# A change to a kernel

A Trainium2 kernel in Tile for eight cores. Each change is traced through the code before it is run; then its result is given, and at the end why.

## The inputs

From the reference program:

~~~python
kernel_name = 'mk_seq_preln_d1_jaxref_r4_3eaa76'
~~~

The reference program's inputs, by name, type and shape, before any split over the cores:

~~~text
L0_attn_x: bfloat16 [8, 1024, 256]
L0_attn_Win0: bfloat16 [768, 256]
L0_attn_bin0: bfloat16 [768]
L0_attn_Wout0: bfloat16 [256, 256]
L0_attn_bout0: bfloat16 [256]
L0_attn_Win1: bfloat16 [768, 256]
L0_attn_bin1: bfloat16 [768]
L0_attn_Wout1: bfloat16 [256, 256]
L0_attn_bout1: bfloat16 [256]
L0_attn_Win2: bfloat16 [768, 256]
L0_attn_bin2: bfloat16 [768]
L0_attn_Wout2: bfloat16 [256, 256]
L0_attn_bout2: bfloat16 [256]
L0_ffn_routing_W: bfloat16 [8, 256]
L0_ffn_expert_bias: bfloat16 [8]
L0_ffn_sW1: bfloat16 [256, 128]
L0_ffn_sb1: bfloat16 [128]
L0_ffn_sW2: bfloat16 [128, 256]
L0_ffn_sb2: bfloat16 [256]
L0_ffn_rW1: bfloat16 [8, 256, 128]
L0_ffn_rb1: bfloat16 [8, 128]
L0_ffn_rW2: bfloat16 [8, 128, 256]
L0_ffn_rb2: bfloat16 [8, 256]
~~~

## The kernel

This version passes the check below.

~~~python
import concourse.bass as bass
import concourse.tile as tile
from concourse import mybir
from concourse.masks import make_identity
DT = mybir.dt
BF, F16, F32, FR = DT.bfloat16, DT.float16, DT.float32, DT.float32r
A = mybir.AluOpType
AF = mybir.ActivationFunctionType
AX = mybir.AxisListType
SCALE = 1.0 / (32.0 ** 0.5)
EPS = 1e-5
def input_shard_spec():
    return {"L0_attn_x": (("core_a", "core_b", "hbm"), None, None)}
class Level:
    pass
def kernel(tc, ins, outs):
    nc = tc.nc
    x = ins["L0_attn_x"]
    out = outs[0]
    every = nc.dram_tensor("every_rows", [8, 8, 128, 256], BF)
    from contextlib import ExitStack
    es = ExitStack()
    with es:
        cst = es.enter_context(tc.tile_pool(name="cst", bufs=1))
        wrk = es.enter_context(tc.tile_pool(name="wrk", bufs=2))
        ldes = ExitStack()
        pmm = es.enter_context(tc.tile_pool(name="pmm", bufs=2, space=bass.MemoryType.PSUM))
        pS = es.enter_context(tc.tile_pool(name="pS", bufs=2, space=bass.MemoryType.PSUM))
        pA = es.enter_context(tc.tile_pool(name="pA", bufs=1, space=bass.MemoryType.PSUM))
        ld = ldes.enter_context(tc.tile_pool(name="ld", bufs=1))
        def mmt(shape, dt=F32):
            return pmm.tile(shape, dt, tag="mm", name="mm")
        nc.scalar.preload_act_table_set("natural_log_exp_and_others")
        xt = cst.tile([128, 8, 256], BF, name="xt")
        xr = x[0].rearrange("(t p) d -> p t d", p=128)
        nc.sync.dma_start(out=xt[:, 0:4], in_=xr[:, 0:4])
        wn = []
        for l in range(3):
            w = ld.tile([128, 6, 256], BF, name=f"wn{l}")
            (nc.scalar if l == 0 else nc.sync).dma_start(
                out=w[:], in_=ins[f"L0_attn_Win{l}"][:, :].rearrange("(n p) m -> p n m", p=128))
            wo = ld.tile([128, 2, 256], BF, name=f"won{l}")
            nc.sync.dma_start(
                out=wo[:], in_=ins[f"L0_attn_Wout{l}"][:, :].rearrange("(n p) m -> p n m", p=128))
            wn.append((w, wo))
        brow = ld.tile([33, 128], BF, name="brow")
        for l in range(3):
            nc.sync.dma_start(out=brow[6 * l:6 * l + 6], in_=ins[f"L0_attn_bin{l}"][:].rearrange("(r c) -> r c", c=128))
            nc.sync.dma_start(out=brow[18 + 2 * l:20 + 2 * l], in_=ins[f"L0_attn_bout{l}"][:].rearrange("(r c) -> r c", c=128))
        nc.sync.dma_start(out=brow[24:25], in_=ins["L0_ffn_sb1"][:].rearrange("(r c) -> r c", c=128))
        nc.sync.dma_start(out=brow[25:33], in_=ins["L0_ffn_rb1"][:, :])
        bo2row = cst.tile([1, 256], BF, name="bo2row")
        nc.sync.dma_start(out=bo2row[:], in_=ins["L0_attn_bout2"][:].rearrange("(r c) -> r c", r=1))
        nc.sync.dma_start(out=xt[:, 4:8], in_=xr[:, 4:8])
        w1 = cst.tile([128, 9, 2, 128], BF, name="w1")
        nc.sync.dma_start(out=w1[:, 0], in_=ins["L0_ffn_sW1"][:, :].rearrange("(m p) h -> p m h", p=128))
        nc.sync.dma_start(out=w1[:, 1:9], in_=ins["L0_ffn_rW1"][:, :, :].rearrange("e (m p) h -> p e m h", p=128))
        w2 = cst.tile([128, 9, 256], BF, name="w2")
        nc.sync.dma_start(out=w2[:, 0], in_=ins["L0_ffn_sW2"][:, :])
        nc.sync.dma_start(out=w2[:, 1:9], in_=ins["L0_ffn_rW2"][:, :, :].rearrange("e h d -> h e d"))
        b2 = cst.tile([9, 256], BF, name="b2")
        nc.sync.dma_start(out=b2[0:8], in_=ins["L0_ffn_rb2"][:, :])
        nc.sync.dma_start(out=b2[8:9], in_=ins["L0_ffn_sb2"][:].rearrange("(r c) -> r c", r=1))
        rwn = ld.tile([8, 256], BF, name="rwn")
        nc.sync.dma_start(out=rwn[:], in_=ins["L0_ffn_routing_W"][:, :])
        ebb = cst.tile([128, 8], BF, name="ebb")
        nc.sync.dma_start(out=ebb[:], in_=ins["L0_ffn_expert_bias"][:].rearrange("(r c) -> r c", r=1).broadcast_to([128, 8]))
        idf = cst.tile([128, 128], F32, name="idf")
        make_identity(nc, idf[:])
        idb = cst.tile([128, 128], BF, name="idb")
        nc.vector.tensor_copy(idb[:], idf[:])
        ones_b = cst.tile([128, 128], BF, name="ones_b")
        nc.vector.memset(ones_b[:], 1.0)
        ones_f = cst.tile([128, 32], F32, name="ones_f")
        nc.vector.memset(ones_f[:], 1.0)
        ones_h = cst.tile([128, 32], F16, name="ones_h")
        nc.vector.memset(ones_h[:], 1.0)
        epst = cst.tile([128, 1], F32, name="epst")
        nc.vector.memset(epst[:], EPS)
        half = cst.tile([128, 8], F32, name="half")
        nc.vector.memset(half[:], 0.5)
        sel = cst.tile([8, 8, 128], BF, name="sel")
        nc.vector.tensor_copy(sel[:], idb[0:8, 0:8].unsqueeze(2).broadcast_to([8, 8, 128]))
        shp = []
        for g in range(2):
            s = cst.tile([128, 4, 4, 32], BF, name=f"shp{g}")
            nc.vector.memset(s[:], 0.0)
            shp.append(s)
        xTh = cst.tile([128, 2, 512], FR, tag="curh1", name="xTh")
        xTl = cst.tile([128, 2, 512], FR, tag="curl1", name="xTl")
        mv = cst.tile([128, 4, 2], F32, name="mv")
        for t in range(4):
            st = wrk.tile([128, 6], F32, name="st")
            nc.vector.bn_stats(st[:], xt[:, t])
            nc.vector.bn_aggr(mv[:, t], st[:])
        rstd = cst.tile([128, 4], F32, name="rstd")
        mh = cst.tile([128, 4], F32, name="mh")
        nc.vector.memset(mh[:], -0.5)
        ve = cst.tile([128, 4], F32, name="ve")
        nc.vector.tensor_scalar(ve[:], mv[:, :, 1], EPS, None, A.add)
        nc.gpsimd.tensor_tensor(rstd[:], ve[:], mh[:], A.pow)
        xn = ld.tile([128, 4, 256], F32, name="xn")
        for t in range(4):
            nc.vector.tensor_scalar(xn[:, t], xt[:, t], mv[:, t, 0:1], rstd[:, t:t + 1], A.subtract, A.mult)
        for m in range(2):
            ps = mmt([128, 512])
            for t in range(4):
                nc.tensor.transpose(ps[:, 128 * t:128 * t + 128], xn[:, t, 128 * m:128 * m + 128], idf[:])
            nc.scalar.copy(xTh[:, m], ps[:])
            nc.vector.tensor_tensor(xTl[:, m], ps[:], xTh[:, m].bitcast(F32), A.subtract)
        bT = cst.tile([128, 33], F32, name="bT")
        wT, woT, bo = [None] * 3, [None] * 3, [None] * 2
        psb = mmt([128, 64], BF)
        nc.tensor.transpose(psb[:, 0:33], brow[:], idb[0:33, 0:33])
        nc.vector.tensor_copy(bT[:], psb[:, 0:33])
        def prep_win(l):
            w, _ = wn[l]
            t_ = (ld if l == 0 else cst).tile([128, 2, 768], FR, name=f"wT{l}")
            wT[l] = t_
            def half(m):
                ps = mmt([128, 1024], BF)
                for n in range(6):
                    nc.tensor.transpose(ps[:, 128 * n:128 * n + 128], w[:, n, 128 * m:128 * m + 128], idb[:])
                (nc.vector.tensor_copy if m else nc.scalar.copy)(t_[:, m], ps[:, 0:768])
            return [lambda m=m: half(m) for m in range(2)]
        def prep_wout(l):
            _, wo = wn[l]
            to = cst.tile([128, 2, 256], FR, name=f"woT{l}")
            woT[l] = to
            def go():
                ps = mmt([128, 1024], BF)
                for m in range(2):
                    for n in range(2):
                        nc.tensor.transpose(ps[:, 256 * m + 128 * n:256 * m + 128 * n + 128],
                                            wo[:, n, 128 * m:128 * m + 128], idb[:])
                nc.vector.tensor_copy(to[:], ps[:, 0:512])
            def bias():
                bv = cst.tile([128, 2, 2], FR, name=f"bv{l}")
                nc.vector.tensor_copy(bv[:], bT[:, 6 * l + 4:6 * l + 6].unsqueeze(2).broadcast_to([128, 2, 2]))
                b_ = cst.tile([128, 2], F32, name=f"boe{l}")
                ps = mmt([128, 2, 2])
                for n in range(2):
                    for m in range(2):
                        nc.tensor.matmul(ps[:, n], lhsT=to[:, m, 128 * n:128 * n + 128], rhs=bv[:, m], start=m == 0, stop=m == 1)
                nc.vector.tensor_tensor(b_[:], ps[:, :, 0], bT[:, 18 + 2 * l:20 + 2 * l], A.add)
                bo[l] = b_
            def bias2():
                bv2 = ld.tile([128, 2, 128], FR, name="bv2")
                nc.vector.tensor_copy(bv2[:], bT[:, 16:18].unsqueeze(2).broadcast_to([128, 2, 128]))
                ps = mmt([128, 256])
                for m in range(2):
                    nc.tensor.matmul(ps[:], lhsT=bv2[:, m], rhs=to[:, m], start=m == 0, stop=False)
                nc.tensor.matmul(ps[:], lhsT=ones_b[0:1, :], rhs=bo2row[:], start=False, stop=True)
                nc.vector.tensor_copy(bo2[:], ps[:])
                psr = mmt([128, 64], BF)
                for m in range(2):
                    nc.tensor.transpose(psr[:, 8 * m:8 * m + 8], rwn[:, 128 * m:128 * m + 128], idb[0:8, 0:8])
                nc.vector.tensor_copy(rwT[:], psr[:, 0:16])
            return [go, bias if l < 2 else bias2]
        bo2 = cst.tile([128, 256], F32, name="bo2")
        rwT = cst.tile([128, 2, 8], BF, name="rwT")
        def split(hi, lo, ps, bias=None):
            if bias is None:
                nc.scalar.copy(hi, ps)
                nc.vector.tensor_tensor(lo, ps, hi.bitcast(F32), A.subtract)
            else:
                nc.scalar.activation(hi, ps, AF.Identity, bias=bias)
                nc.vector.scalar_tensor_tensor(lo, ps, bias, hi.bitcast(F32), A.add, A.subtract)
        geo = [
            dict(C=128, S=64, rows=512, blocks=[(0, 512)], vbase=[64 * c for c in range(7)], sb=[(0, 4), (4, 7)]),
            dict(C=256, S=192, rows=832, blocks=[(0, 512), (512, 320)],
                 vbase=[192 * c + 128 * t for c in range(4) for t in range(2)], sb=[(0, 2), (2, 4)]),
            dict(C=512, S=448, rows=960, blocks=[(0, 512), (512, 448)],
                 vbase=[448 * c + 128 * t for c in range(2) for t in range(4)], sb=[(0, 1), (1, 2)]),
        ]
        L = []
        for l in range(3):
            R = geo[l]["rows"]
            QK = F32 if l == 0 else FR
            nv = len(geo[l]["vbase"])
            d = dict(geo[l])
            d["qh"] = cst.tile([128, 2, R], QK, tag=f"qh{l % 2}", name="qh")
            d["kh"] = cst.tile([128, 2, R], QK, tag=f"kh{l % 2}", name="kh")
            if l:
                d["ql"] = cst.tile([128, 2, R], FR, tag=f"ql{l % 2}", name="ql")
                d["kl"] = cst.tile([128, 2, R], FR, tag=f"kl{l % 2}", name="kl")
            d["V"] = cst.tile([128, nv, 256], F32 if l == 0 else BF, tag=f"V{l % 2}", name="V")
            if l == 1:
                d["Vl"] = cst.tile([128, nv, 256], BF, tag="Vl", name="Vl")
            d["cur"] = (xTh, xTl) if l == 0 else tuple(
                cst.tile([128, 2, 1024], FR, tag=f"cur{x_}{l - 1}", name="cur") for x_ in "hl")
            L.append(d)
        def qkv_items(l, bi):
            d = L[l]
            b0, bn = d["blocks"][bi]
            curs = d["cur"]
            def qk(n):
                ps = mmt([128, 512])
                i = 0
                for cur in curs:
                    for m in range(2):
                        nc.tensor.matmul(ps[:, 0:bn], lhsT=wT[l][:, m, 128 * n:128 * n + 128],
                                         rhs=cur[:, m, b0:b0 + bn], start=i == 0, stop=i == 3)
                        i += 1
                g = n % 2
                bias = bT[:, 6 * l + n:6 * l + n + 1] if n < 2 else None
                nm = "q" if n < 2 else "k"
                hi = d[nm + "h"][:, g, b0:b0 + bn]
                if l == 0:
                    if bias is not None:
                        nc.vector.tensor_scalar(hi, ps[:, 0:bn], bias, None, A.add)
                    else:
                        nc.scalar.copy(hi, ps[:, 0:bn])
                else:
                    split(hi, d[nm + "l"][:, g, b0:b0 + bn], ps[:, 0:bn], bias)
            def vv(vis):
                ps = mmt([128, 2, 256])
                for x_, vi in enumerate(vis):
                    vb = d["vbase"][vi]
                    i = 0
                    for cur in curs:
                        for m in range(2):
                            nc.tensor.matmul(ps[:, x_], lhsT=cur[:, m, vb:vb + 128], rhs=wT[l][:, m, 512:768],
                                             start=i == 0, stop=i == 3)
                            i += 1
                nn = len(vis)
                vs = d["V"][:, vis[0]:vis[0] + nn]
                nc.scalar.copy(vs, ps[:, 0:nn])
                if l == 1:
                    nc.vector.tensor_tensor(d["Vl"][:, vis[0]:vis[0] + nn], ps[:, 0:nn], vs, A.subtract)
            vl = [vi for vi, vb in enumerate(d["vbase"]) if (vb + 128 <= b0 + bn) and (bi == 0 or vb + 128 > b0)]
            its = [lambda n=n: qk(n) for n in (0, 2, 1, 3)]
            for i in range(0, len(vl), 2):
                its.append(lambda v=vl[i:i + 2]: vv(v))
            return its
        units = [(l, s, g) for l in range(3) for s in range(2) for g in range(2)]
        US = {}
        def ugeo(u):
            l, s, g = u
            d = L[l]
            c0, c1 = d["sb"][s]
            chs = list(range(c0, c1))
            return l, s, g, d, chs, d["C"], d["S"], len(chs) * d["C"], d["C"] // 128
        def p1_items(u):
            l, s, g, d, chs, C, S, W, nkt = ugeo(u)
            st = US[u] = {}
            qh, kh = d["qh"], d["kh"]
            c0 = chs[0]
            if l == 0:
                us = [[(c - c0, 128 * (c - c0), S * c, S * c) for c in chs]]
            elif l == 1:
                us = [[(2 * (c - c0) + t, 256 * t, S * c + 128 * t, S * c) for t in range(2)] for c in chs]
            else:
                us = [[(t, 0, S * c0 + 128 * t, S * c0)] for t in range(4)]
            def go(un, p):
                if "mx" not in st:
                    st["mx"] = wrk.tile([128, 4, 4], F32, name="mx")
                tiles = [mmt([128, 512]) for _ in range(2)]
                for ui, (qt, col, q0, k0) in enumerate(un):
                    for hh in range(2):
                        r = slice(64 * p + 32 * hh, 64 * p + 32 * hh + 32)
                        nc.tensor.matmul(tiles[hh][:, col:col + C], lhsT=qh[r, g, q0:q0 + 128],
                                         rhs=kh[r, g, k0:k0 + C], start=ui == 0, stop=ui == len(un) - 1)
                q0 = un[0][0]
                for hh in range(2):
                    nc.vector.tensor_reduce(
                        st["mx"][:, q0:q0 + len(un), 2 * p + hh],
                        tiles[hh][:, 0:len(un) * C].rearrange("q (t k) -> q t k", k=C),
                        axis=AX.X, op=A.max, negate=True)
            return [lambda un=un, p=p: go(un, p) for un in us for p in range(2)]
        def shift(u):
            l, s, g, d, chs, C, S, W, nkt = ugeo(u)
            st = US[u]
            nqt = W // 128
            sh, mx = shp[g], st["mx"]
            nc.vector.tensor_copy(sh[:, 0:nqt, :, 0], mx[:, 0:nqt])
            nc.vector.tensor_tensor(sh[:, 0:nqt, :, 1], mx[:, 0:nqt], sh[:, 0:nqt, :, 0], A.subtract)
            pt = mmt([128, 512], BF)
            for t in range(nqt):
                nc.tensor.transpose(pt[:, 128 * t:128 * t + 128], sh[:, t].rearrange("p h r -> p (h r)"), idb[:])
            shT = st["shT"] = wrk.tile([128, 512], BF, name="shT")
            nc.vector.tensor_copy(shT[:, 0:W], pt[:, 0:W])
        def p2(u, kt, p):
            l, s, g, d, chs, C, S, W, nkt = ugeo(u)
            st = US[u]
            if p == 0:
                st["P", kt] = wrk.tile([128, 4, 512], [F32, F16, BF][l], tag="P", name="P")
            P = st["P", kt]
            ps = pS.tile([128, 2, 512], F32, tag="S", name="S2")
            terms = [(d["kh"], d["qh"])] if l == 0 else [(d["kh"], d["qh"]), (d["kh"], d["ql"]), (d["kl"], d["qh"])]
            for ti, (ka, qa) in enumerate(terms):
                for ci, c in enumerate(chs):
                    for hh in range(2):
                        r = slice(64 * p + 32 * hh, 64 * p + 32 * hh + 32)
                        nc.tensor.matmul(ps[:, hh, C * ci:C * ci + C],
                                         lhsT=ka[r, g, S * c + 128 * kt:S * c + 128 * kt + 128],
                                         rhs=qa[r, g, S * c:S * c + C],
                                         start=ti == 0 and ci == 0, stop=False)
            for hh in range(2):
                r = slice(64 * p + 32 * hh, 64 * p + 32 * hh + 32)
                nc.tensor.matmul(ps[:, hh, 0:W], lhsT=ones_b[r, :], rhs=st["shT"][r, 0:W], start=False, stop=True)
            nc.scalar.activation(P[:, 2 * p:2 * p + 2, 0:W], ps[:, :, 0:W], AF.Exp, scale=SCALE)
        def pv(u, kt):
            l, s, g, d, chs, C, S, W, nkt = ugeo(u)
            st = US[u]
            if kt == 0:
                st["aO"] = pA.tile([128, 512], F32, tag="aO", name="aO")
                st["aS"] = pA.tile([128, 512], F32, tag="aS", name="aS")
            aO, aS, P = st["aO"], st["aS"], st["P", kt]
            ones = [ones_f, ones_h, ones_b][l]
            for j in range(4):
                nc.tensor.matmul(aS[32 * j:32 * j + 32, 0:W], lhsT=ones[:, 0:32], rhs=P[:, j, 0:W],
                                 start=kt == 0, stop=kt == nkt - 1, tile_position=(0, 32 * j))
            vs = [d["V"], d["Vl"]] if l == 1 else [d["V"]]
            for vi_, Vx in enumerate(vs):
                for ci, c in enumerate(chs):
                    for j in range(4):
                        nc.tensor.matmul(aO[32 * j:32 * j + 32, C * ci:C * ci + C],
                                         lhsT=Vx[:, (c * nkt + kt), 128 * g + 32 * j:128 * g + 32 * j + 32],
                                         rhs=P[:, j, C * ci:C * ci + C],
                                         start=kt == 0 and vi_ == 0 and ci == 0,
                                         stop=kt == nkt - 1 and vi_ == len(vs) - 1 and ci == len(chs) - 1,
                                         tile_position=(0, 32 * j))
            if kt == nkt - 1:
                rinv = wrk.tile([128, 512], F32, name="rinv", bufs=1)
                nc.scalar.activation(rinv[:, 0:W], aS[:, 0:W], AF.Ln)
                nc.scalar.activation(rinv[:, 0:W], rinv[:, 0:W], AF.Exp, scale=-1.0)
                oh = wrk.tile([128, 512], FR, tag=f"oh{g}", name="oh", bufs=1)
                if l < 2:
                    of = wrk.tile([128, 512], F32, name="of", bufs=1)
                    ol = wrk.tile([128, 512], FR, tag=f"ol{g}", name="ol", bufs=1)
                    nc.vector.tensor_tensor(of[:, 0:W], aO[:, 0:W], rinv[:, 0:W], A.mult)
                    nc.gpsimd.tensor_copy(oh[:, 0:W], of[:, 0:W])
                    nc.gpsimd.tensor_tensor(ol[:, 0:W], of[:, 0:W], oh[:, 0:W].bitcast(F32), A.subtract)
                    st["O"] = (oh, ol)
                else:
                    nc.vector.tensor_tensor(oh[:, 0:W], aO[:, 0:W], rinv[:, 0:W], A.mult)
                    st["O"] = (oh,)
        def outproj_items(l, s):
            W = ugeo((l, s, 0))[7]
            nh, nl = L[l + 1]["cur"]
            def go(n):
                On = [US[l, s, g]["O"] for g in range(2)]
                ps = mmt([128, 512])
                i = 0
                for ti in range(2):
                    for m in range(2):
                        nc.tensor.matmul(ps[:, 0:W], lhsT=woT[l][:, m, 128 * n:128 * n + 128],
                                         rhs=On[m][ti][:, 0:W], start=i == 0, stop=i == 3)
                        i += 1
                o0 = 512 * s
                split(nh[:, n, o0:o0 + W], nl[:, n, o0:o0 + W], ps[:, 0:W], bo[l][:, n:n + 1])
            return [lambda n=n: go(n) for n in range(2)]
        FS = {}
        def ffn1(si, t):
            if t == 0:
                FS["x1"] = ffn.tile([128, 4, 256], F32, name="x1", bufs=1)
                FS["hT"] = ffn.tile([128, 2, 512], BF, name="hT")
                FS["cT"] = ffn.tile([9, 512], BF, name="cT")
            x1, hT, cT = FS["x1"], FS["hT"], FS["cT"]
            On = [US[2, si, g]["O"] for g in range(2)]
            ps = mmt([128, 256])
            for m in range(2):
                nc.tensor.matmul(ps[:], lhsT=On[m][0][:, 128 * t:128 * t + 128], rhs=woT[2][:, m],
                                 start=m == 0, stop=m == 1)
            xb = ffn.tile([128, 256], F32, name="xb")
            nc.gpsimd.tensor_tensor(xb[:], xt[:, 4 * si + t], bo2[:], A.add)
            nc.vector.tensor_tensor(x1[:, t], ps[:], xb[:], A.add)
            st = ffn.tile([128, 6], F32, name="st2")
            m2 = ffn.tile([128, 2], F32, name="m2")
            nc.vector.bn_stats(st[:], x1[:, t])
            nc.vector.bn_aggr(m2[:], st[:])
            r2 = ffn.tile([128, 1], F32, name="r2")
            nc.scalar.activation(r2[:], m2[:, 1:2], AF.Ln, bias=epst[:])
            nc.scalar.activation(r2[:], r2[:], AF.Exp, scale=-0.5)
            hb = ffn.tile([128, 256], BF, name="hb")
            nc.vector.tensor_scalar(hb[:], x1[:, t], m2[:, 0:1], r2[:], A.subtract, A.mult)
            FS["hb", t] = hb
        def ffn2(si, t):
            x1, hT, cT, hb = FS["x1"], FS["hT"], FS["cT"], FS["hb", t]
            pt = mmt([128, 512], BF)
            for m in range(2):
                nc.tensor.transpose(pt[:, 128 * m:128 * m + 128], hb[:, 128 * m:128 * m + 128], idb[:])
            nc.vector.tensor_copy(hT[:, :, 128 * t:128 * t + 128], pt[:, 0:256].rearrange("p (m c) -> p m c", m=2))
            lg = mmt([128, 8])
            for m in range(2):
                nc.tensor.matmul(lg[:], lhsT=hT[:, m, 128 * t:128 * t + 128], rhs=rwT[:, m], start=m == 0, stop=m == 1)
            lo_ = ffn.tile([128, 8], F32, name="lo_")
            nc.vector.tensor_tensor(lo_[:], lg[:], ebb[:], A.add)
            top = ffn.tile([128, 8], F32, name="top")
            nc.vector.max(top[:], lo_[:])
            ab = ffn.tile([128, 8], F32, name="ab")
            nc.scalar.activation(ab[:], lo_[:], AF.Abs)
            nc.scalar.activation(ab[:], ab[:], AF.Exp, scale=-1.0)
            nc.scalar.activation(ab[:], ab[:], AF.Ln, bias=1.0)
            sp = ffn.tile([128, 8], F32, name="sp")
            nc.vector.scalar_tensor_tensor(sp[:], lo_[:], 0.0, ab[:], A.max, A.add)
            sq = ffn.tile([128, 8], F32, name="sq")
            nc.gpsimd.tensor_tensor(sq[:], sp[:], half[:], A.pow)
            cc = ffn.tile([128, 16], BF, name="cc")
            nc.vector.memset(cc[:, 8:16], 1.0)
            nc.vector.scalar_tensor_tensor(cc[:, 0:8], lo_[:], top[:, 1:2], sq[:], A.is_ge, A.mult)
            FS["cc", t] = cc
        def ffn3(si, t):
            pc = mmt([128, 128], BF)
            nc.tensor.transpose(pc[0:9, :], FS["cc", t][:, 0:9], idb[:])
            nc.vector.tensor_copy(FS["cT"][:, 128 * t:128 * t + 128], pc[0:9, :])
        def ffnH(e):
            hT, cT = FS["hT"], FS["cT"]
            if e == 0:
                FS["H"] = ffn.tile([128, 9, 512], BF, name="H", bufs=1)
            H = FS["H"]
            ps = mmt([128, 512])
            for m in range(2):
                nc.tensor.matmul(ps[:], lhsT=w1[:, e, m], rhs=hT[:, m], start=m == 0, stop=m == 1)
            nc.scalar.activation(H[:, e], ps[:], AF.Silu, bias=bT[:, 24 + e:25 + e])
        def ffnC(e):
            H, cT = FS["H"], FS["cT"]
            pb = mmt([128, 512])
            nc.tensor.matmul(pb[:], lhsT=sel[:, e - 1], rhs=cT[0:8, :], start=True, stop=True)
            nc.vector.tensor_tensor(H[:, e], pb[:], H[:, e], A.mult)
        def ffny(si, t):
            if t == 0:
                FS["yo"] = ffn.tile([128, 4, 256], BF, name="yo")
            yo, H, x1 = FS["yo"], FS["H"], FS["x1"]
            ps = mmt([128, 256])
            ts_ = slice(128 * t, 128 * t + 128)
            nc.tensor.matmul(ps[:], lhsT=FS["cT"][:, ts_], rhs=b2[:], start=True, stop=False)
            for e in range(9):
                nc.tensor.matmul(ps[:], lhsT=H[:, e, ts_], rhs=w2[:, e], start=False, stop=e == 8)
            nc.vector.tensor_tensor(yo[:, t], ps[:], x1[:, t], A.add)
            pc_ = 4 * si + t
            inc = cc_.remote_dma_broadcast_einops(every[pc_], yo[:, t], remote_sem=cc_.sems[pc_], repeat="R p f -> S R p f")
            cc_.wait_inc(cc_.sems[pc_], inc, acquire=[every[pc_]])
            nc.sync.dma_start(out=out[:, 128 * pc_:128 * pc_ + 128, :], in_=every[pc_])
        def ffn_items(si):
            its = []
            for t in range(4):
                its.append(lambda t=t: ffn1(si, t))
                if t:
                    its.append(lambda t=t - 1: ffn2(si, t))
                if t > 1:
                    its.append(lambda t=t - 2: ffn3(si, t))
            its.append(lambda: ffn2(si, 3))
            its.append(lambda: ffn3(si, 2))
            def hall():
                for e in range(9):
                    ffnH(e)
                    if e == 1:
                        ffn3(si, 3)
                    if e > 2:
                        ffnC(e - 2)
                nc.scalar.preload_act_table_set("natural_log_exp_and_others")
                for e in (7, 8):
                    ffnC(e)
            its.append(hall)
            its += [lambda t=t: ffny(si, t) for t in range(4)]
            return its
        cc_ = es.enter_context(tc.collective(replica_groups=[list(range(8))], shared_outs=[every[i] for i in range(8)], sems=8))
        ENG = mybir.EngineType
        with tc.manual_schedule(engines={ENG.PE, ENG.Activation}):
            for f in prep_win(0) + qkv_items(0, 0) + p1_items(units[0]):
                f()
            pend = []
            for i, u in enumerate(units):
                l, s, g, d, chs, C, S, W, nkt = ugeo(u)
                side = []
                if i == 0:
                    side += prep_wout(0) + prep_win(1)
                if i == 1:
                    side += prep_wout(1) + prep_win(2) + prep_wout(2)
                nxt = p1_items(units[i + 1]) if i + 1 < len(units) else []
                if i == 3:
                    ldes.close()
                    ffn = es.enter_context(tc.tile_pool(name="ffn", bufs=2, reuse_waits="tile"))
                aux = []
                if i >= 2 and i % 2 == 0 and i <= 8:
                    ll, ss = divmod(i // 2 - 1, 2)
                    aux = outproj_items(ll, ss) + qkv_items(ll + 1, ss)
                if i == 10:
                    F = ffn_items(0)
                    aux = F[:-5]
                if i == 11:
                    aux = F[-5:]
                shift(u)
                pairs = [(kt, p) for kt in range(nkt) for p in range(2)]
                n = len(pairs)
                k1 = 0
                for k, (kt, p) in enumerate(pairs):
                    p2(u, kt, p)
                    if pend and (p == 0):
                        pv(*pend.pop(0))
                    if p == 1:
                        pend.append((u, kt))
                    a_, b_ = (len(nxt) * k) // n, (len(nxt) * (k + 1)) // n
                    for f in nxt[a_:b_]:
                        f()
                    sd = side + aux if n == 2 else aux
                    lo_k = 1 if n > 2 else 0
                    if k >= lo_k:
                        a_, b_ = (len(sd) * (k - lo_k)) // (n - lo_k), (len(sd) * (k - lo_k + 1)) // (n - lo_k)
                        for f in sd[a_:b_]:
                            f()
            pv(*pend.pop(0))
            for f in ffn_items(1):
                f()
~~~

## The check

Each version is built for the chip and then run in the instruction-level simulator with its race detector on. The run must end, and the outputs must be finite and agree with the reference within bounds. A version can fail by a data race, a semaphore race, a deadlock, NaN or inf, wrong values, a read of memory that it has not written, or a refusal by the build. The simulator fills memory that was never written with NaN and refuses most reads of bytes that still belong to an earlier tile. Tile gives a tile its slot at its first write; tiles of one tag take their slots in the order in which the code first writes them, while other ready work may be reordered; a deadlock over slots is found when the kernel is built.

## Change 1, to the kernel above

~~~diff
--- before.py
+++ after.py
@@ -25,8 +25,7 @@
         wrk = es.enter_context(tc.tile_pool(name="wrk", bufs=2))
         ldes = ExitStack()
         pmm = es.enter_context(tc.tile_pool(name="pmm", bufs=2, space=bass.MemoryType.PSUM))
-        pS = es.enter_context(tc.tile_pool(name="pS", bufs=2, space=bass.MemoryType.PSUM))
-        pA = es.enter_context(tc.tile_pool(name="pA", bufs=1, space=bass.MemoryType.PSUM))
+        pS = es.enter_context(tc.tile_pool(name="pS", bufs=3, space=bass.MemoryType.PSUM))
         ld = ldes.enter_context(tc.tile_pool(name="ld", bufs=1))
         def mmt(shape, dt=F32):
             return pmm.tile(shape, dt, tag="mm", name="mm")
@@ -52,15 +51,6 @@
         bo2row = cst.tile([1, 256], BF, name="bo2row")
         nc.sync.dma_start(out=bo2row[:], in_=ins["L0_attn_bout2"][:].rearrange("(r c) -> r c", r=1))
         nc.sync.dma_start(out=xt[:, 4:8], in_=xr[:, 4:8])
-        w1 = cst.tile([128, 9, 2, 128], BF, name="w1")
-        nc.sync.dma_start(out=w1[:, 0], in_=ins["L0_ffn_sW1"][:, :].rearrange("(m p) h -> p m h", p=128))
-        nc.sync.dma_start(out=w1[:, 1:9], in_=ins["L0_ffn_rW1"][:, :, :].rearrange("e (m p) h -> p e m h", p=128))
-        w2 = cst.tile([128, 9, 256], BF, name="w2")
-        nc.sync.dma_start(out=w2[:, 0], in_=ins["L0_ffn_sW2"][:, :])
-        nc.sync.dma_start(out=w2[:, 1:9], in_=ins["L0_ffn_rW2"][:, :, :].rearrange("e h d -> h e d"))
-        b2 = cst.tile([9, 256], BF, name="b2")
-        nc.sync.dma_start(out=b2[0:8], in_=ins["L0_ffn_rb2"][:, :])
-        nc.sync.dma_start(out=b2[8:9], in_=ins["L0_ffn_sb2"][:].rearrange("(r c) -> r c", r=1))
         rwn = ld.tile([8, 256], BF, name="rwn")
         nc.sync.dma_start(out=rwn[:], in_=ins["L0_ffn_routing_W"][:, :])
         ebb = cst.tile([128, 8], BF, name="ebb")
@@ -280,62 +270,65 @@
                 nc.tensor.transpose(pt[:, 128 * t:128 * t + 128], sh[:, t].rearrange("p h r -> p (h r)"), idb[:])
             shT = st["shT"] = wrk.tile([128, 512], BF, name="shT")
             nc.vector.tensor_copy(shT[:, 0:W], pt[:, 0:W])
-        def p2(u, kt, p):
+        def p2(u, kt):
             l, s, g, d, chs, C, S, W, nkt = ugeo(u)
             st = US[u]
-            if p == 0:
-                st["P", kt] = wrk.tile([128, 4, 512], [F32, F16, BF][l], tag="P", name="P")
-            P = st["P", kt]
-            ps = pS.tile([128, 2, 512], F32, tag="S", name="S2")
+            P = st["P", kt] = (ld.tile([128, 4, 512], F32, tag="P0", name="P", bufs=2) if l == 0
+                               else wrk.tile([128, 4, 512], [F32, F16, BF][l], tag="P", name="P", bufs=5))
+            ps = [pS.tile([128, 2, 512], F32, tag="S", name="S2") for _ in range(2)]
             terms = [(d["kh"], d["qh"])] if l == 0 else [(d["kh"], d["qh"]), (d["kh"], d["ql"]), (d["kl"], d["qh"])]
             for ti, (ka, qa) in enumerate(terms):
                 for ci, c in enumerate(chs):
-                    for hh in range(2):
-                        r = slice(64 * p + 32 * hh, 64 * p + 32 * hh + 32)
-                        nc.tensor.matmul(ps[:, hh, C * ci:C * ci + C],
+                    for j in range(4):
+                        r = slice(32 * j, 32 * j + 32)
+                        nc.tensor.matmul(ps[j // 2][:, j % 2, C * ci:C * ci + C],
                                          lhsT=ka[r, g, S * c + 128 * kt:S * c + 128 * kt + 128],
                                          rhs=qa[r, g, S * c:S * c + C],
                                          start=ti == 0 and ci == 0, stop=False)
-            for hh in range(2):
-                r = slice(64 * p + 32 * hh, 64 * p + 32 * hh + 32)
-                nc.tensor.matmul(ps[:, hh, 0:W], lhsT=ones_b[r, :], rhs=st["shT"][r, 0:W], start=False, stop=True)
-            nc.scalar.activation(P[:, 2 * p:2 * p + 2, 0:W], ps[:, :, 0:W], AF.Exp, scale=SCALE)
-        def pv(u, kt):
+            for j in range(4):
+                r = slice(32 * j, 32 * j + 32)
+                nc.tensor.matmul(ps[j // 2][:, j % 2, 0:W], lhsT=ones_b[r, :], rhs=st["shT"][r, 0:W], start=False, stop=True)
+            for p in range(2):
+                nc.scalar.activation(P[:, 2 * p:2 * p + 2, 0:W], ps[p][:, :, 0:W], AF.Exp, scale=SCALE)
+        def pv(u, hf):
             l, s, g, d, chs, C, S, W, nkt = ugeo(u)
             st = US[u]
-            if kt == 0:
-                st["aO"] = pA.tile([128, 512], F32, tag="aO", name="aO")
-                st["aS"] = pA.tile([128, 512], F32, tag="aS", name="aS")
-            aO, aS, P = st["aO"], st["aS"], st["P", kt]
+            if hf == 0:
+                st["oh"] = wrk.tile([128, 512], FR, tag=f"oh{g}", name="oh", bufs=1)
+                st["O"] = (st["oh"],)
+                if l < 2:
+                    st["ol"] = wrk.tile([128, 512], FR, tag=f"ol{g}", name="ol", bufs=1)
+                    st["O"] = (st["oh"], st["ol"])
+            q0, q1 = 256 * hf, min(256 * hf + 256, W)
+            w = q1 - q0
+            cs = [(max(q0, C * ci), min(q1, C * ci + C), c) for ci, c in enumerate(chs) if C * ci < q1 and C * ci + C > q0]
+            acc = mmt([128, 512])
             ones = [ones_f, ones_h, ones_b][l]
-            for j in range(4):
-                nc.tensor.matmul(aS[32 * j:32 * j + 32, 0:W], lhsT=ones[:, 0:32], rhs=P[:, j, 0:W],
-                                 start=kt == 0, stop=kt == nkt - 1, tile_position=(0, 32 * j))
             vs = [d["V"], d["Vl"]] if l == 1 else [d["V"]]
-            for vi_, Vx in enumerate(vs):
-                for ci, c in enumerate(chs):
-                    for j in range(4):
-                        nc.tensor.matmul(aO[32 * j:32 * j + 32, C * ci:C * ci + C],
-                                         lhsT=Vx[:, (c * nkt + kt), 128 * g + 32 * j:128 * g + 32 * j + 32],
-                                         rhs=P[:, j, C * ci:C * ci + C],
-                                         start=kt == 0 and vi_ == 0 and ci == 0,
-                                         stop=kt == nkt - 1 and vi_ == len(vs) - 1 and ci == len(chs) - 1,
-                                         tile_position=(0, 32 * j))
-            if kt == nkt - 1:
-                rinv = wrk.tile([128, 512], F32, name="rinv", bufs=1)
-                nc.scalar.activation(rinv[:, 0:W], aS[:, 0:W], AF.Ln)
-                nc.scalar.activation(rinv[:, 0:W], rinv[:, 0:W], AF.Exp, scale=-1.0)
-                oh = wrk.tile([128, 512], FR, tag=f"oh{g}", name="oh", bufs=1)
-                if l < 2:
-                    of = wrk.tile([128, 512], F32, name="of", bufs=1)
-                    ol = wrk.tile([128, 512], FR, tag=f"ol{g}", name="ol", bufs=1)
-                    nc.vector.tensor_tensor(of[:, 0:W], aO[:, 0:W], rinv[:, 0:W], A.mult)
-                    nc.gpsimd.tensor_copy(oh[:, 0:W], of[:, 0:W])
-                    nc.gpsimd.tensor_tensor(ol[:, 0:W], of[:, 0:W], oh[:, 0:W].bitcast(F32), A.subtract)
-                    st["O"] = (oh, ol)
-                else:
-                    nc.vector.tensor_tensor(oh[:, 0:W], aO[:, 0:W], rinv[:, 0:W], A.mult)
-                    st["O"] = (oh,)
+            for kt in range(nkt):
+                P = st["P", kt]
+                for j in range(4):
+                    nc.tensor.matmul(acc[32 * j:32 * j + 32, 256:256 + w], lhsT=ones[:, 0:32], rhs=P[:, j, q0:q1],
+                                     start=kt == 0, stop=False, tile_position=(0, 32 * j))
+                for vi_, Vx in enumerate(vs):
+                    for ci, (x0, x1_, c) in enumerate(cs):
+                        for j in range(4):
+                            nc.tensor.matmul(acc[32 * j:32 * j + 32, x0 - q0:x1_ - q0],
+                                             lhsT=Vx[:, (c * nkt + kt), 128 * g + 32 * j:128 * g + 32 * j + 32],
+                                             rhs=P[:, j, x0:x1_], start=False,
+                                             stop=kt == nkt - 1 and vi_ == len(vs) - 1 and ci == len(cs) - 1,
+                                             tile_position=(0, 32 * j))
+            rinv = wrk.tile([128, 256], F32, name="rinv")
+            nc.scalar.activation(rinv[:, 0:w], acc[:, 256:256 + w], AF.Ln)
+            nc.scalar.activation(rinv[:, 0:w], rinv[:, 0:w], AF.Exp, scale=-1.0)
+            oh = st["oh"][:, q0:q1]
+            if l < 2:
+                of = wrk.tile([128, 256], F32, name="of")
+                nc.vector.tensor_tensor(of[:, 0:w], acc[:, 0:w], rinv[:, 0:w], A.mult)
+                nc.gpsimd.tensor_copy(oh, of[:, 0:w])
+                nc.gpsimd.tensor_tensor(st["ol"][:, q0:q1], of[:, 0:w], oh.bitcast(F32), A.subtract)
+            else:
+                nc.vector.tensor_tensor(oh, acc[:, 0:w], rinv[:, 0:w], A.mult)
         def outproj_items(l, s):
             W = ugeo((l, s, 0))[7]
             nh, nl = L[l + 1]["cur"]
@@ -461,46 +454,67 @@
         with tc.manual_schedule(engines={ENG.PE, ENG.Activation}):
             for f in prep_win(0) + qkv_items(0, 0) + p1_items(units[0]):
                 f()
+            quads = [(u, kt) for u in units for kt in range(geo[u[0]]["C"] // 128)]
+            start = {}
+            for qi, (u, kt) in enumerate(quads):
+                start.setdefault(u, qi)
+            NQ = len(quads)
+            pos = [[] for _ in range(NQ + 1)]
+            shift(units[0])
+            def at(p, items, w=1):
+                n = len(items)
+                for i_, f in enumerate(items):
+                    pos[p + (i_ * w) // n].append(f)
+            at(0, prep_wout(0) + prep_win(1))
+            at(1, prep_wout(1) + prep_win(2) + prep_wout(2))
+            for l, s_ in ((0, 0), (0, 1), (1, 0), (1, 1)):
+                e_ = start[l, s_, 1] + geo[l]["C"] // 128
+                its = outproj_items(l, s_) + qkv_items(l + 1, s_)
+                if (l, s_) == (0, 0):
+                    at(3, its)
+                else:
+                    at(e_, its, 2)
+            for u in units[1:]:
+                a_, n = start[u], geo[u[0]]["C"] // 128
+                p_ = a_ - n - 1
+                if u[0] == 0:
+                    p_ = a_ - 1
+                elif u[1:] == (0, 0):
+                    p_ = a_ - n if u[0] == 2 else 3
+                    p_ = 3 if u[0] == 1 else a_ - 2
+                elif u[1:] == (0, 1):
+                    p_ = max(p_, start[u[0], 0, 0])
+                elif u[1:] == (1, 0):
+                    p_ = max(p_, start[u[0], 0, 0] + 2)
+                at(p_, p1_items(u), min(n, a_ - p_))
+            def closeld():
+                nonlocal ffn, w1, w2, b2
+                ldes.close()
+                ffn = es.enter_context(tc.tile_pool(name="ffn", bufs=2, reuse_waits="tile"))
+                w1 = ffn.tile([128, 9, 2, 128], BF, name="w1", bufs=1)
+                nc.sync.dma_start(out=w1[:, 0], in_=ins["L0_ffn_sW1"][:, :].rearrange("(m p) h -> p m h", p=128))
+                nc.sync.dma_start(out=w1[:, 1:9], in_=ins["L0_ffn_rW1"][:, :, :].rearrange("e (m p) h -> p e m h", p=128))
+                w2 = ffn.tile([128, 9, 256], BF, name="w2", bufs=1)
+                nc.sync.dma_start(out=w2[:, 0], in_=ins["L0_ffn_sW2"][:, :])
+                nc.sync.dma_start(out=w2[:, 1:9], in_=ins["L0_ffn_rW2"][:, :, :].rearrange("e h d -> h e d"))
+                b2 = ffn.tile([9, 256], BF, name="b2", bufs=1)
+                nc.sync.dma_start(out=b2[0:8], in_=ins["L0_ffn_rb2"][:, :])
+                nc.sync.dma_start(out=b2[8:9], in_=ins["L0_ffn_sb2"][:].rearrange("(r c) -> r c", r=1))
+            ffn = w1 = w2 = b2 = None
+            F0 = ffn_items(0)
+            at(start[2, 1, 0] + 1, F0, 7)
             pend = []
-            for i, u in enumerate(units):
-                l, s, g, d, chs, C, S, W, nkt = ugeo(u)
-                side = []
-                if i == 0:
-                    side += prep_wout(0) + prep_win(1)
-                if i == 1:
-                    side += prep_wout(1) + prep_win(2) + prep_wout(2)
-                nxt = p1_items(units[i + 1]) if i + 1 < len(units) else []
-                if i == 3:
-                    ldes.close()
-                    ffn = es.enter_context(tc.tile_pool(name="ffn", bufs=2, reuse_waits="tile"))
-                aux = []
-                if i >= 2 and i % 2 == 0 and i <= 8:
-                    ll, ss = divmod(i // 2 - 1, 2)
-                    aux = outproj_items(ll, ss) + qkv_items(ll + 1, ss)
-                if i == 10:
-                    F = ffn_items(0)
-                    aux = F[:-5]
-                if i == 11:
-                    aux = F[-5:]
-                shift(u)
-                pairs = [(kt, p) for kt in range(nkt) for p in range(2)]
-                n = len(pairs)
-                k1 = 0
-                for k, (kt, p) in enumerate(pairs):
-                    p2(u, kt, p)
-                    if pend and (p == 0):
-                        pv(*pend.pop(0))
-                    if p == 1:
-                        pend.append((u, kt))
-                    a_, b_ = (len(nxt) * k) // n, (len(nxt) * (k + 1)) // n
-                    for f in nxt[a_:b_]:
-                        f()
-                    sd = side + aux if n == 2 else aux
-                    lo_k = 1 if n > 2 else 0
-                    if k >= lo_k:
-                        a_, b_ = (len(sd) * (k - lo_k)) // (n - lo_k), (len(sd) * (k - lo_k + 1)) // (n - lo_k)
-                        for f in sd[a_:b_]:
-                            f()
-            pv(*pend.pop(0))
-            for f in ffn_items(1):
+            for qi, (u, kt) in enumerate(quads):
+                if qi == start[1, 1, 0]:
+                    closeld()
+                p2(u, kt)
+                done = pend
+                pend = []
+                for f in done + pos[qi]:
+                    f()
+                if kt == geo[u[0]]["C"] // 128 - 1:
+                    pend = [lambda u=u: pv(u, 0), lambda u=u: pv(u, 1)]
+                if qi + 1 < NQ and quads[qi + 1][1] == 0:
+                    shift(quads[qi + 1][0])
+            for f in pend + ffn_items(1):
                 f()
~~~

### Trace

1. The hunks in order.
 - Hunk 1: `pS` goes from `bufs=2` to `bufs=3`; pool `pA` (tags `aO`, `aS`) is removed.
 - Hunk 2: `w1`, `w2`, `b2` and their five DMAs leave `cst`.
 - Hunk 3: `p2(u, kt)` does all four heads with two `pS` tiles. P is tag `P0` in `ld` (F32, 2 slots) for level 0, and tag `P` in `wrk` (5 slots) otherwise.
 - Hunk 3, continued: `pv(u, hf)` takes one 256-column half, with O and sums in one `mm` bank. `rinv` and `of` become [128, 256].
 - Hunk 4: the unit loop becomes 28 quads with `pos` lists. `closeld` closes `ld` at quad 8 and loads `w1`, `w2`, `b2` into `ffn`.

2. PSUM. An `S` tile is 2*512*4 = 4096 bytes, two banks. Three take 6 and `mm` takes 2, so 8 of 8 banks are used.

3. Can SBUF hold the new pools? Bytes per partition, each tile padded to 32.
 - `cst`: xt 4096, bo2row 512, ebb 32, idf 512, idb 256, ones 256+128+64, epst 32, half 32, sel 2048, shp 2048 = 10016.
 - The four cur tags add 32768 (42784). mv, rstd, mh, ve add 128 and bT 160 (43072). wT1 and wT2 add 12288, woT 6144, bv and boe 128, bo2 1024, rwT 32 (62688).
 - qh0, kh0, ql0, kl0 are 4*7680; the odd ones are 4*6656; V0 7168, V1 4096, Vl 4096. `cst` is 135392.
 - `wrk`: st 64, mx 128, shT 2048, P 20480, rinv 2048, of 2048, oh 4096, ol 4096 = 35008.
 - `ld`: wn and won 12288, brow 256, rwn 512, xn 4096, wT0 6144, bv2 1024, P0 16384 = 40704.
 - The total is 211104. The Trainium skill's SBUF page gives 224 less 16 KiB, about 208 KiB, so about 1,700 bytes remain.
 - `ffn`: weights 9728, x1 4096, hT 4096, cT 2048, xb 2048, hb 1024, H 9216, yo 4096 and under 600 of small tiles, about 36.9 KB. That is less than `ld`. It fits narrowly.

4. `p2` banks. `ps[j // 2][:, j % 2, ...]` gives row tiles 0 to 3 four distinct banks, so no two row tiles share one. Each bank gets its start at `ti == 0 and ci == 0`; later chunks overwrite where bits are clear, and `ones_b` closes over 0:W. The pair needs two of three slots. The third frees when the previous quad's exps finish, and those precede in ACT order.

5. Does sharing one bank in `pv` lose sums? For each j the first instruction is the sums matmul with `start=kt == 0`, output on partitions 32j..32j+31. The PSUM page states that this clears the bank only on the quadrants written. O matmuls with `start=False` then meet clear bits in columns 0:w and overwrite. At kt=1 no start occurs, so both groups add. Sums use columns 256:256+w, disjoint. No second start comes in the tile's life, so the values hold.

6. Column ranges.
 - Level 0, s=0: hf=0 gives chunks 0 and 1, hf=1 gives chunks 2 and 3.
 - Level 0, s=1, W=384: hf=1 gives q0=256, q1=384, w=128; only ci=2 satisfies the filter, as (256, 384).
 - Level 1: one chunk per half. Level 2: (0, 256) and (256, 512) of the same chunk.
 - `oh` is written on exactly 0:W, which is what `outproj_items` reads. `nc.vector.tensor_tensor(of..., acc..., rinv...)` has one PSUM input, and the GpSimd operands are all SBUF.

7. Starts are 0,1,2,3 / 4,6,8,10 / 12,16,20,24. Each unit's `p1_items` must finish before its `shift`.
 - Level 0 units 1 to 3: positions 0, 1, 2.
 - (1,0,0): position 3, appended after outproj/qkv in `pos[3]`. (1,0,1): 4,5. (1,1,0): 6,7. (1,1,1): 7,8.
 - (2,0,0): 10,11. (2,0,1): 12–15. (2,1,0): 15–18. (2,1,1): 19–22.
 - qkv(1,0) runs at 3, qkv(1,1) at 4,5, qkv(2,0) at 8,9, qkv(2,1) at 12,13. Every p1 follows the rows it reads; for instance (1,1,0) needs rows to 832, complete at 5.
 - At most two `mx` tiles live together, as at positions 7, 15 and 19; its pool has two slots.

8. P lifetimes. `pv(u, ·)` runs right after `p2(u+1, 0)`. At level 2 that is 4+1 = 5 live tiles against 5 slots; at level 0 it is 1+1 = 2 against 2. `p2(u+1, 1)` takes a slot after `pv` has read it. `shT` has at most two tiles.

9. Is there a slot deadlock on `oh0`, with `bufs=1`? At quad 3 `done` runs `pv((0,1,0), ·)` before `pos[3]`, where `outproj_items(0, 0)` still reads the `oh0` of (0,0,0). So the new tile's first write is traced before the old one's last read.
 - That write is `nc.gpsimd.tensor_copy(oh, of...)`; it must wait for the outproj matmuls.
 - What do those matmuls wait for? On PE: two `acc` groups, then outproj. Each `acc` is freed by the VectorE multiply into `of`. `of` and `rinv` have two slots each, last used by pv((0,0,1)), whose copies go to `oh1` and `ol1`, free of this wait.
 - ACT's Ln/Exp also need no `oh`. Outproj therefore proceeds and frees `oh0` and `ol0`, and GpSimd then continues. GpSimd is outside the manual set, so nothing needed is pinned behind the copy. No cycle forms.

10. The other `oh` reuses. outproj(0,1) is at position 4, before pv(1,0,0) at 6. outproj(1,0) is at 8, before pv(1,1,0) at 10. outproj(1,1) is at 12, before pv(2,0,0) at 16. F0 has 16 items over 7 positions from 21: ffn1(0,3) is item 6, 42//16 = 2, position 23. pv(2,1,0), whose VectorE write reuses `oh0`, runs at 24. Here the old reads come first.

11. Aliased tags. Level 2 qh/kh/cur writes start at 8. Level 0 `qh0` and `kh0` are last read at quad 3, `V0` at quad 4, and `xTh` in the prologue. Those close.

12. `closeld` at quad 8. The last `ld` users are wn, rwn and bv2 at positions 0 and 1, and P0 in pv((0,1,1)) at quad 4. Nothing uses `ld` later. `nonlocal ffn, w1, w2, b2` finds its bindings in `ffn = w1 = w2 = b2 = None`. `ffn_items(0)` called before it only builds closures; the first use is at 21. The five DMAs write all of `w1`, `w2`, `b2`, including row 8 of `b2`.

13. Names and states. `p1_items` runs once per unit (`units[1:]`), so `US` is not reset. `bo[0]` is set at position 0 and read inside `go` at 3. `wT` and `woT` are bound when the `prep_*` calls run. `hall` (item 11, 77//16 = 4) sits whole in `pos[25]`, so its Silu group is not mixed with p2 exps and it preloads the exp set again. F0 ends at 27, before `ffn_items(1)` reassigns `FS`.

14. Weighing. No certain fault was found. The riskiest new access is the early write of `oh0` at quad 3, closed because nothing that outproj waits for, neither the `acc` matmuls, the Ln/Exp nor the VectorE multiply into `of`, needs the new `oh0`. The shared `acc` bank is closed by the one start per quadrant. The SBUF margin of about 1,700 bytes is the remaining exposure. The forecast is a pass.

Verdict before the run: it passes the check (chance of passing: 80 in 100).

### Result

The version passed the check.

## Why change 1 passed

A near version read memory that it had not written, or went out of bounds:

~~~text
concourse.bass_interp.WorkerFailure: Worker process crashed during simulation: 1 (exit code 1), 2 (exit code 1), 3 (exit code 1), 4 (exit code 1), 5 (exit code 1), 6 (exit code 1), 7 (exit code 1), 8 (exit code 1)
Worker 1 raised RuntimeError: Attempt to read data for sbuf tensor qh_212 (id: 44) accessed memory that's uninitialized
(The other workers' errors are in this exception's `raised`, and on stderr.)
~~~

From that version to this one:

~~~diff
--- before.py
+++ after.py
@@ -468,25 +468,24 @@
             at(0, prep_wout(0) + prep_win(1))
             at(1, prep_wout(1) + prep_win(2) + prep_wout(2))
-            for i, u in enumerate(units[1:], 1):
+            for l, s_ in ((0, 0), (0, 1), (1, 0), (1, 1)):
+                e_ = start[l, s_, 1] + geo[l]["C"] // 128
+                its = outproj_items(l, s_) + qkv_items(l + 1, s_)
+                if (l, s_) == (0, 0):
+                    at(3, its)
+                else:
+                    at(e_, its, 2)
+            for u in units[1:]:
                 a_, n = start[u], geo[u[0]]["C"] // 128
-                its = lambda u=u: p1_items(u)
+                p_ = a_ - n - 1
                 if u[0] == 0:
                     p_ = a_ - 1
                 elif u[1:] == (0, 0):
-                    p_ = None
-                else:
-                    p_ = max(a_ - n - 1, start[u[0], u[1], 0] - n if u[2] == 0 else 0)
-                u_ = u
-                if p_ is not None:
-                    at(p_, p1_items(u_), min(n, a_ - p_))
-            for l, s_ in ((0, 0), (0, 1), (1, 0), (1, 1)):
-                e_ = start[l, s_, 1] + geo[l]["C"] // 128
-                its = outproj_items(l, s_) + qkv_items(l + 1, s_)
-                if s_ == 0:
-                    nx = start[l + 1, 0, 0]
-                    at(nx - 1, its)
-                    at(nx - 1, p1_items((l + 1, 0, 0)))
-                else:
-                    at(e_, its, 2)
+                    p_ = a_ - n if u[0] == 2 else 3
+                    p_ = 3 if u[0] == 1 else a_ - 2
+                elif u[1:] == (0, 1):
+                    p_ = max(p_, start[u[0], 0, 0])
+                elif u[1:] == (1, 0):
+                    p_ = max(p_, start[u[0], 0, 0] + 2)
+                at(p_, p1_items(u), min(n, a_ - p_))
             def closeld():
                 nonlocal ffn, w1, w2, b2
@@ -512,12 +511,5 @@
                 done = pend
                 pend = []
-                for f in done[:1]:
-                    f()
-                lst = pos[qi]
-                for f in lst[:len(lst) // 2]:
-                    f()
-                for f in done[1:]:
-                    f()
-                for f in lst[len(lst) // 2:]:
+                for f in done + pos[qi]:
                     f()
                 if kt == geo[u[0]]["C"] // 128 - 1:
~~~

Rule, from the code and the message: code is traced in list order, so a `p1_items` entry must follow the `qkv_items` that fill its `qh` and `kh`. The shared schedule is where this could most easily break. `at` only appends to `pos`, so both the position and the order of `at` calls count.

In the near version the loop over `units[1:]` ran first. For (1,0,1), a_=6 and n=2 give p_ = max(3, 0) = 3. Its first items therefore entered `pos[3]` ahead of the `at(nx - 1, its)` that put `qkv_items(1, 0)` there. The score matmul `lhsT=qh[r, g, q0:q0 + 128]` thus preceded every write of level 1's `qh`. The message, an uninitialized read of `qh_212`, fits; it names no unit, but level 1's inversion comes first in the code. (2,0,1) had the same inversion at position 11. The last hunk of the repair removes a second fault that the message does not report: at quad 4 the near version ran the first `outproj_items(0, 1)` item before `pv` of (0,1,1) had written its second half.

The passing version appends projections first. `at(3, its)` precedes the p1 of (1,0,0) within position 3, and `p_ = max(p_, start[u[0], 0, 0])` moves (1,0,1) to 4 and (2,0,1) to 12. Level 2's block 0 is projected at 8 and 9, before (2,0,0) reads it at 10. Block 1 of levels 1 and 2 is complete at 5 and 13, before p1 of (1,1,0) at 6 and (2,1,0) at 15.

On a chip. No chip run of this version is shown, and a pass in the simulator leaves that open.

The trace in hindsight. The forecast was right. Step 7 decided it: it listed every p1 position against its projection and noted that (1,0,0) is "appended after outproj/qkv in `pos[3]`", the ordering that the near version kept for (1,0,0) but broke for (1,0,1). Step 14 ranked the `oh0` reuse as riskiest instead, but the p1 order had already been closed. Steps 1 and 12 are false where they say "their five DMAs" and "The five DMAs": `w1`, `w2` and `b2` take two each, six in all. The level 2 ranges in step 7 hold: each unit there has eight items, and those of (2,0,1), (2,1,0) and (2,1,1) land two to a position. The other counts hold on recount, including 211104 bytes and F0's 16 items. The pass settles for this check the doubts over the narrow SBUF margin, the shared `acc` bank and the early `oh0` write. No step rested on left-out lines.

To carry over. When work items are moved into position lists, check for each reader both its position and its append order within that position against the item that writes its tile, especially for the first units of each new level.
